# A change to a kernel

A Trainium2 kernel in Tile for eight cores. Each change is traced through the code before it is run; then its result is given, and at the end why.

## The inputs

From the reference program:

~~~python
kernel_name = 'mk_cond_resid_d1_seqx_r2_4806c4'
_drawn_inputs = setup_float32
def setup_float32(seed: int=0):
    np.random.seed(seed)
    _w = jnp.asarray
    def _rec_inputs():
        import jax
        import jax.numpy as jnp
        _rk = jax.random.key(0)
        x = 0.000341 + 1 * jax.random.normal(jax.random.fold_in(_rk, 1), (4, 1024, 512), jnp.float32)
        _lenS = 1024 - jax.random.randint(jax.random.fold_in(_rk, 7), (4,), 0, max(1, 1024 // 4) + 1, jnp.int32)
        _lenS2 = 1024 - jax.random.randint(jax.random.fold_in(_rk, 8), (4,), 0, max(1, 1024 // 4) + 1, jnp.int32)
        cond_512 = -0.003599 + 1.01223 * jax.random.normal(jax.random.fold_in(_rk, 11), (4, 256), jnp.float32)
        return (x, cond_512)
    x, cond_512 = _rec_inputs()
    def _L0_cond_setup():
        import jax, jax.numpy as jnp
        import numpy as np
        B, L, D = (8, 1024, 512)
        key = jax.random.key(0)
        k0, k1, k2, k3 = jax.random.split(key, 4)
        hidden0 = jax.random.normal(k0, (B, D // 2), dtype=jnp.float32)
        hidden1 = jax.random.normal(k1, (B, D // 2), dtype=jnp.float32)
        x = jax.random.normal(k2, (B, L, D), dtype=jnp.float32)
        W = jax.random.normal(k3, (3 * D, D), dtype=jnp.float32) * (1.0 / np.sqrt(3 * D))
        b = jnp.zeros((D,), dtype=jnp.float32)
        return {'hidden0': hidden0, 'hidden1': hidden1, 'x': x, 'W': W, 'b': b}
    _L0_cond_all = _L0_cond_setup()
    _L0_cond_in = {k: v for k, v in _L0_cond_all.items() if k in ('W', 'b')}
    del _L0_cond_all
    return {'x': x, 'cond_512': cond_512, 'L0_cond_W': _L0_cond_in['W'], 'L0_cond_b': _L0_cond_in['b']}
def setup_float32(seed=0):
    import zlib
    import numpy as np
    out = dict(_drawn_inputs(seed))
    spreads = {'L0_cond_b': (0.0, 0.1)}
    factors = {}
    for name, (base, spread) in spreads.items():
        noise = np.random.default_rng([zlib.crc32(name.encode()), seed]).standard_normal(out[name].shape)
        drawn = base * np.exp(spread * noise) if base else spread * noise
        out[name] = jnp.asarray(drawn.astype(out[name].dtype))
    for name, factor in factors.items():
        out[name] = (out[name] * factor).astype(out[name].dtype)
    return out
def setup_inputs():
    return {k: jnp.asarray(v).astype(jnp.bfloat16) for k, v in setup_float32(0).items()}
~~~

## The kernel

This version passes the check below.

~~~python
from concourse import bass, mybir
from concourse.libnrt import (
    PhysicalAddress,
    get_dma_mask_from_physical,
    logical_to_physical_core_id,
)
from concourse.masks import make_identity
BF = mybir.dt.bfloat16
F32 = mybir.dt.float32
ALU = mybir.AluOpType
AX = mybir.AxisListType
ET = mybir.EngineType
NB, L, D = 4, 1024, 512
H = D // 2
P = 128
XG = [[0], [1], [2], [3]]
BYJ = [True, False, False, False]
JGROUPS = [[0], [1], [2, 3], [4, 5], [6, 7]]
TGROUPS = [[0], [1], [2, 3], [4, 5], [6, 7]]
PAIRS = [[0, 1], [4, 5], [2, 3], [6, 7]]
def input_shard_spec():
    return {
        "x": (None, ("core_a", "core_b"), None),
        "cond_512": (None, ("core_a", "core_b")),
        "L0_cond_W": (None, "hbm"),
        "L0_cond_b": ("hbm",),
    }
def _phys(arm, rank):
    return logical_to_physical_core_id(arm.logical - arm.logical % 8 + rank, arm.node_id_4)
def _mask(src, dst):
    return get_dma_mask_from_physical(src, dst)
def _popcount(m):
    return bin(m).count("1")
def kernel(tc, ins, outs):
    nc = tc.nc
    x, cond, W, b = ins["x"], ins["cond_512"], ins["L0_cond_W"], ins["L0_cond_b"]
    out = outs[0]
    nx = len(XG)
    slot_of = {}
    k = nx + 1
    for t in range(NB):
        for j in range(2) if BYJ[t] else [None]:
            for grp in JGROUPS if BYJ[t] else TGROUPS:
                if grp != [0]:
                    for r in grp:
                        slot_of[t, j, r] = k
                    k += 1
    nsems = k
    with (
        tc.tile_pool(name="const", bufs=1) as const,
        tc.tile_pool(name="work", bufs=1) as work,
        tc.tile_pool(name="psT", bufs=3, space=bass.MemoryType.PSUM) as psT,
        tc.tile_pool(name="psM", bufs=3, space=bass.MemoryType.PSUM) as psM,
        tc.tile_pool(name="psS", bufs=1, space=bass.MemoryType.PSUM) as psS,
        tc.manual_schedule(engines={ET.PE, ET.SP, ET.DVE, ET.Activation, ET.Pool}),
    ):
        xt = [const.tile([P, 2, D], BF, name=f"x{t}") for t in range(NB)]
        w2 = const.tile([P, 4, H], BF, name="w2")
        w1 = const.tile([P, 4, H], BF, name="w1")
        w3 = const.tile([64, 2, H], BF, name="w3")
        cT = const.tile([64, NB], BF, name="cT")
        bcol = const.tile([P, 2], BF, name="bcol")
        ones = const.tile([P, 1], BF, name="ones")
        junk = const.tile([P, 512], BF, name="junk")
        ident_t = const.tile([P, P], BF, name="ident")
        ident = ident_t[:]
        F = [4 * len(gr) + (2 * NB if i == 0 else 0) for i, gr in enumerate(XG)]
        PB = [const.tile([P, 4, 2, F[i]], F32, name=f"pb{i}") for i in range(nx)]
        pay = [const.tile([P, F[i]], F32, name=f"pay{i}") for i in range(nx)]
        O = [[const.tile([P, 2, 2, H], BF, name=f"o{t}_{g}") for g in range(4)] for t in range(NB)]
        def load_x(eng, t):
            eng.dma_start(out=xt[t][:], in_=x[t].rearrange("(p j) k -> p j k", j=2))
        load_x(nc.sync, 0)
        nc.gpsimd.dma_start(out=cT[:], in_=cond[:, :].rearrange("b k -> k b"), allow_slow_non_contiguous=True)
        nc.gpsimd.dma_start(out=bcol[:], in_=b[:].rearrange("(o p) -> p o", o=2), allow_slow_non_contiguous=True)
        with tc.collective(
            replica_groups=[list(range(8))],
            shared_outs=[p[:] for p in PB] + [o[:, :, 1, :] if g == 0 else o[:] for oo in O for g, o in enumerate(oo)],
            sems=nsems,
        ) as cc:
            LS = cc.sems[nx]
            for arm in tc.SwitchCoreId([ET.Activation], n=128):
                g = (arm.logical % 8) // 2
                nc.scalar.dma_start(
                    out=w3[:],
                    in_=W[2 * D : 3 * D, :].rearrange("(k q) n -> q k n", k=2)[64 * g : 64 * g + 64, :, :],
                )
            nc.sync.dma_start(out=w1[:], in_=W[0:D, :].rearrange("(c p) n -> p c n", p=P))
            nc.sync.dma_start(out=w2[:], in_=W[D : 2 * D, :].rearrange("(c p) n -> p c n", p=P))
            nc.vector.memset(junk[:], 0.0)
            nc.vector.memset(ident, 0.0)
            nc.vector.memset(ones[:], 1.0 / L)
            pid_v = nc.vector.partition_id()
            hv = pid_v % 2
            hcol = hv * H
            make_identity(nc, ident, nomemset=True)
            nc.vector.tensor_copy(xt[1][0:1, 0, 0:1], w3[0:1, 0, 0:1])
            for t in range(1, NB):
                load_x(nc.sync, t)
            def warm(n, k=512):
                for w in range(n):
                    wps = psM.tile([P, 512], F32, name="ps")
                    nc.tensor.matmul(wps[:, 0:k], lhsT=junk[:, 0:P], rhs=junk[:, 0:k], start=True, stop=True)
            xTs, pss, csTs, bTs, mts, late, css = {}, {}, {}, {}, {}, {}, {}
            pcs = const.tile([P, 2, NB], F32, name="pcs")
            def colsum(i):
                gr = XG[i]
                n = len(gr)
                cs = psS.tile([P, F[i]], F32, name="cs")
                for q, t in enumerate(gr):
                    for c in range(4):
                        for j in range(2):
                            nc.tensor.matmul(cs[:, c * n + q : c * n + q + 1], lhsT=xt[t][:, j, c * P : (c + 1) * P], rhs=ones[:], start=(j == 0), stop=(j == 1))
                if i == 0:
                    for oh in range(2):
                        for kk in range(2):
                            nc.tensor.matmul(
                                cs[:, 4 + NB * oh : 4 + NB * (oh + 1)], lhsT=w3[:, kk, oh * P : (oh + 1) * P], rhs=cT[:], start=(kk == 0), stop=(kk == 1)
                            )
                css[i] = cs
            def payload(i):
                nc.vector.tensor_copy(pay[i][:], css[i][:])
            def bcast(i):
                inc = cc.remote_dma_broadcast_einops(
                    PB[i][:].rearrange("p g h f -> p (g h) f"), pay[i][:], remote_sem=cc.sems[i], repeat="R p f -> S p R f", local_sem=LS
                )
                cc.wait_inc(cc.sems[i], inc, acquire=[PB[i][:]])
            def reduce(i):
                n = len(XG[i])
                csT = work.tile([P, 4, n], BF, name=f"csT{i}")
                with nc.allow_low_precision("mean feeds a bf16 matmul"):
                    nc.vector.tensor_reduce(
                        csT[:].rearrange("p c n -> p (c n)"), PB[i][:, :, 0, 0 : 4 * n].rearrange("p g f -> p f g"), axis=AX.X, op=ALU.add
                    )
                csTs[i] = csT
                if i == 0:
                    nc.vector.tensor_reduce(
                        pcs[:].rearrange("p a b -> p (a b)"),
                        PB[0][:, :, bass.ds(hv, 1), 4 : 4 + 2 * NB].rearrange("p g h f -> p (h f) g"),
                        axis=AX.X,
                        op=ALU.add,
                    )
                    nc.vector.tensor_tensor(pcs[:], pcs[:], bcol[:].unsqueeze(2).to_broadcast([P, 2, NB]), op=ALU.add)
            def bias(i):
                gr = XG[i]
                n = len(gr)
                csT = csTs[i]
                pbT = psS.tile([P, 2, n], F32, name="pbT")
                for oh in range(2):
                    for c in range(4):
                        nc.tensor.matmul(pbT[:, oh, :], lhsT=w2[:, c, oh * P : (oh + 1) * P], rhs=csT[:, c, :], start=(c == 0), stop=(c == 3))
                bT = work.tile([P, 2, n], BF, name=f"bT{i}")
                nc.vector.tensor_tensor(bT[:], pbT[:], pcs[:, :, gr[0] : gr[0] + n], op=ALU.add)
                bTs[i] = bT
            def transp(t, j):
                if j == 0:
                    xTs[t] = work.tile([P, 4, 2, P], BF, name=f"xT{t}")
                tp = psT.tile([P, 4, P], BF, name="tp")
                for c in range(4):
                    nc.tensor.transpose(tp[:, c, :], xt[t][:, j, c * P : (c + 1) * P], ident)
                late[t, j] = tp
            def unload(t, j):
                if j == 0:
                    nc.vector.tensor_copy(xTs[t][:, :, j, :], late[t, j][:])
                else:
                    nc.scalar.copy(xTs[t][:, :, j, :], late[t, j][:])
            def main(t, j, cs=(0, 1, 2, 3)):
                if 0 in cs:
                    pss[t, j] = psM.tile([P, 512], F32, name="ps")
                ps = pss[t, j]
                for c in cs:
                    nc.tensor.matmul(ps[:, 0:H], lhsT=xTs[t][:, c, j, :], rhs=w1[:, c, :], start=(c == 0), stop=False)
            def finish(t, j):
                i = [k for k, gr in enumerate(XG) if t in gr][0]
                q = XG[i].index(t)
                if j == 0:
                    mts[t] = O[t][0][:, :, 0, :]
                ps = pss[t, j]
                for oh in range(2):
                    nc.tensor.matmul(
                        ps[:, oh * P : (oh + 1) * P], lhsT=bTs[i][:, oh, q : q + 1].to_broadcast([P, P]), rhs=ident, start=False, stop=(oh == 1)
                    )
            def emit(t, j):
                ps = pss[t, j]
                nc.vector.scalar_tensor_tensor(mts[t][:, j, :], ps[:, 0:H], 0.0, xt[t][:, j, bass.ds(hcol, H)], op0=ALU.max, op1=ALU.add)
            def ship(t, part=None):
                js = slice(0, 2) if part is None else slice(part, part + 1)
                for arm in tc.SwitchCoreId([ET.Pool], n=128):
                    r = arm.logical % 8
                    if r == 0:
                        continue
                    dst = _phys(arm, 0)
                    pa = PhysicalAddress.from_phys(dst)
                    cc.remote_dma_fused(
                        [
                            bass.RemoteDMATransfer(
                                dma_engine_mask=_mask(arm.pa.phys, dst),
                                pieces=[
                                    (
                                        [bass.Src(mts[t][:, jj, :])],
                                        [bass.Dst(O[t][r // 2][:, jj, r % 2, :], rid=pa.rid, pnc=pa.pnc, write_sem=cc.sems[slot_of[t, part, r]].sem)],
                                    )
                                    for jj in range(js.start, js.stop)
                                ],
                            )
                        ],
                        local_sem=LS,
                    )
            def stores():
                order = [(0, [0], 0), (0, [0], 1), (0, [1], 0), (0, [2, 3], 0), (0, [4, 5], 0)]
                order += [(0, [1], 1), (0, [4, 5], 1), (0, [6, 7], 0), (0, [2, 3], 1), (0, [6, 7], 1)]
                for t in range(1, NB):
                    order += [(t, grp, None) for grp in PAIRS]
                for arm in tc.SwitchCoreId([ET.Pool, ET.SP], n=128):
                    r = arm.logical % 8
                    me = arm.pa.phys
                    sent = nx * nc.gpsimd.remote_dma_broadcast_local_sem_inc
                    if r == 0:
                        for k, (t, grp, j) in enumerate(order):
                            js = slice(0, 2) if j is None else slice(j, j + 1)
                            eng = nc.sync
                            g = grp[0] // 2
                            if grp != [0]:
                                src = grp if grp[0] else grp[1:]
                                tot = sum(_popcount(_mask(_phys(arm, s), me)) for s in src)
                                h = slice(src[0] % 2, 2)
                                cc.wait_inc(cc.sems[slot_of[t, j, src[0]]], tot, acquire=[O[t][g][:, js, h, :]])
                            rows = out[t, g * 256 : (g + 1) * 256, :].rearrange("(p j) n -> p j n", j=2)[:, js, :]
                            if grp == [0]:
                                eng.dma_start(out=rows[:, :, 0:H], in_=mts[t][:, js, :])
                            elif len(grp) == 1:
                                h = grp[0] % 2
                                eng.dma_start(out=rows[:, :, h * H : (h + 1) * H], in_=O[t][g][:, js, h, :])
                            else:
                                eng.dma_start(out=rows, in_=O[t][g][:, js].rearrange("p j h n -> p j (h n)"))
                    else:
                        sent += sum(2 if bj else 1 for bj in BYJ) * _popcount(_mask(me, _phys(arm, 0)))
                    cc.wait_inc(LS, sent, acquire_for_writing=[p[:] for p in pay] + ([mts[u] for u in range(NB)] if r else []), block_collective=True)
            warm(5)
            warm(1, 128)
            colsum(0)
            payload(0)
            bcast(0)
            transp(0, 0)
            unload(0, 0)
            transp(0, 1)
            unload(0, 1)
            warm(2, 128)
            main(0, 0, (0,))
            reduce(0)
            bias(0)
            main(0, 0, (1, 2, 3))
            finish(0, 0)
            emit(0, 0)
            main(0, 1)
            colsum(1)
            payload(1)
            finish(0, 1)
            emit(0, 1)
            ship(0, 0)
            bcast(1)
            ship(0, 1)
            transp(1, 0)
            unload(1, 0)
            transp(1, 1)
            unload(1, 1)
            colsum(2)
            payload(2)
            bcast(2)
            transp(2, 0)
            main(1, 0, (0, 1))
            reduce(1)
            bias(1)
            main(1, 0, (2, 3))
            main(1, 1, (0, 1))
            finish(1, 0)
            emit(1, 0)
            main(1, 1, (2, 3))
            finish(1, 1)
            emit(1, 1)
            ship(1)
            unload(2, 0)
            transp(2, 1)
            unload(2, 1)
            reduce(2)
            bias(2)
            main(2, 0)
            colsum(3)
            finish(2, 0)
            emit(2, 0)
            payload(3)
            bcast(3)
            main(2, 1)
            finish(2, 1)
            emit(2, 1)
            ship(2)
            transp(3, 0)
            unload(3, 0)
            transp(3, 1)
            unload(3, 1)
            reduce(3)
            bias(3)
            main(3, 0)
            finish(3, 0)
            emit(3, 0)
            main(3, 1)
            finish(3, 1)
            emit(3, 1)
            ship(3)
            stores()
~~~

## The check

Each version is built for the chip and then run in the instruction-level simulator with its race detector on. The run must end, and the outputs must be finite and agree with the reference within bounds. A version can fail by a data race, a semaphore race, a deadlock, NaN or inf, wrong values, a read of memory that it has not written, or a refusal by the build. The simulator fills memory that was never written with NaN and refuses most reads of bytes that still belong to an earlier tile. Tile gives a tile its slot at its first write; tiles of one tag take their slots in the order in which the code first writes them, while other ready work may be reordered; a deadlock over slots is found when the kernel is built.

## Change 1, to the kernel above

~~~diff
--- before.py
+++ after.py
@@ -36,16 +36,7 @@
     x, cond, W, b = ins["x"], ins["cond_512"], ins["L0_cond_W"], ins["L0_cond_b"]
     out = outs[0]
     nx = len(XG)
-    slot_of = {}
-    k = nx + 1
-    for t in range(NB):
-        for j in range(2) if BYJ[t] else [None]:
-            for grp in JGROUPS if BYJ[t] else TGROUPS:
-                if grp != [0]:
-                    for r in grp:
-                        slot_of[t, j, r] = k
-                    k += 1
-    nsems = k
+    nsems = nx + 1 + 7
     with (
         tc.tile_pool(name="const", bufs=1) as const,
         tc.tile_pool(name="work", bufs=1) as work,
@@ -198,7 +189,7 @@
                                 pieces=[
                                     (
                                         [bass.Src(mts[t][:, jj, :])],
-                                        [bass.Dst(O[t][r // 2][:, jj, r % 2, :], rid=pa.rid, pnc=pa.pnc, write_sem=cc.sems[slot_of[t, part, r]].sem)],
+                                        [bass.Dst(O[t][r // 2][:, jj, r % 2, :], rid=pa.rid, pnc=pa.pnc, write_sem=cc.sems[nx + r].sem)],
                                     )
                                     for jj in range(js.start, js.stop)
                                 ],
@@ -222,9 +213,8 @@
                             g = grp[0] // 2
                             if grp != [0]:
                                 src = grp if grp[0] else grp[1:]
-                                tot = sum(_popcount(_mask(_phys(arm, s), me)) for s in src)
-                                h = slice(src[0] % 2, 2)
-                                cc.wait_inc(cc.sems[slot_of[t, j, src[0]]], tot, acquire=[O[t][g][:, js, h, :]])
+                                for s in src:
+                                    cc.wait_inc(cc.sems[nx + s], _popcount(_mask(_phys(arm, s), me)), acquire=[O[t][g][:, js, s % 2, :]])
                             rows = out[t, g * 256 : (g + 1) * 256, :].rearrange("(p j) n -> p j n", j=2)[:, js, :]
                             if grp == [0]:
                                 eng.dma_start(out=rows[:, :, 0:H], in_=mts[t][:, js, :])
~~~

### Trace

1. The diff in order.
 - Hunk 1 removes `slot_of` and sets `nsems = nx + 1 + 7`.
 - Hunk 2 changes the `write_sem` in `ship` to `cc.sems[nx + r]`, one semaphore per sending core.
 - Hunk 3 replaces one `wait_inc` per group in `stores` by one per source, on `cc.sems[nx + s]`, with that source's popcount and half of `O[t][g]`.
 - No tile, tag, bank or PSUM shape changes.

2. Indices. `nx` is 4, because `XG` has four groups. Broadcasts use `cc.sems[0]` to `cc.sems[3]`, and `LS = cc.sems[nx]` is index 4. Sender r in 1..7 takes index 5..11, and `nsems` is 12, so the top index is 11. Nothing collides with `LS` or the broadcasts. The old count was 5 + 2·4 + 3·4 = 25, so the new one is smaller. No remaining line reads `slot_of`: its two uses, in `ship` and `stores`, are both replaced. This part is sound.

3. Acquired regions. For group [2, 3] the two waits acquire `O[t][1][:, js, 0, :]` and `O[t][1][:, js, 1, :]`; together they are what `h = slice(0, 2)` covered. For [0, 1] in `PAIRS`, `src` is `grp[1:]` = [1], and half 1 of `O[t][0]` is acquired, which lies inside the registered `o[:, :, 1, :]`. For `grp == [1]`, `src` is [1] and the half is 1. The writer targets `O[t][r // 2][:, jj, r % 2, :]`, the same bytes. Coverage is complete.

4. Counts over the whole run. Each sender r calls `ship(0, 0)`, `ship(0, 1)`, `ship(1)`, `ship(2)` and `ship(3)`: five transfers, all to `cc.sems[nx + r]` on core 0. Each adds m = popcount of its mask, as the untouched count for the old slots has it. The total is 5m.
 Waits on core 0 for s = 1: entries (0,[1],0), (0,[1],1), then [0,1] for t = 1, 2, 3. That is five waits of m. For s = 2 and 3: (0,[2,3],0), (0,[2,3],1), then three. For s = 4 and 5: (0,[4,5],0), (0,[4,5],1), three. For s = 6 and 7: likewise. Increments equal waits, so with increments all arriving no wait starves. No deadlock follows from the totals.

5. Order of waits against sends. For every source the waits run j0, j1, t1, t2, t3, and the sends on Pool run in the same order. Is the k-th wait therefore tied to the k-th transfer? It would be if the semaphore could reach k·m only by the first k transfers landing whole. The next steps test that.

6. What separates one ship from the next on a sender. `ship(0, 0)` needs `emit(0, 0)`, and `ship(0, 1)` needs `emit(0, 1)`; between them the code has `bcast(1)`. None of these waits until the first transfer has landed on core 0. The only wait on `LS` is the last line of `stores`, after all five ships. Nothing goes back from core 0 to the sender about `O[0]` either. The broadcast waits on `cc.sems[i]` concern `PB`, issued by each core's own `bcast`. `bcast(1)` and the other broadcasts depend on `payload(i)`, not on the arrival of `O[0]`. So transfers 1 and 2 of one sender, and later ones, can be in flight together.

7. What one increment means. The count is `_popcount(_mask(...))`, so each engine named in the mask contributes one increment for its share. The Trainium skill's DMA page says that engines finish independently, that when two DMAs in flight share one semaphore the wait for the earlier one can pass because early engine completions of the later one fill the count, and that one semaphore per in-flight slot is needed. Nothing orders DMAs across engines.
 With m = 2 as an example: engine A finishes its shares of `ship(0, 0)` and `ship(0, 1)`, giving 2, while engine B still writes its share of `ship(0, 0)`. The first wait of 2 passes. Core 0 then stores `O[0][g][:, 0:1, h, :]` with B's share not landed.

8. Could one engine per mask close this? With m = 1, on a chip the strongly ordered increment lands only after every earlier write of that engine, so there the k-th count would imply the k-th transfer. The body of `get_dma_mask_from_physical` is not printed. The code counts the mask's bits everywhere instead of using 1, which points at masks of several engines. With several bits the question of step 5 is answered no.

9. Middle and last trips. The wait for t = 1 needs the cumulative 3m, and the increments of `ship(2)` can help fill it. Before `ship(2)`, reduction 2 needs every core's broadcast 2, which says nothing about a write to `O[1]`. The last wait, at 5m, needs everything, so only that one is exact. The first four waits per source each accept different sets of increments.

10. How it differs from the removed form. Each (t, j, group) had its own semaphore; two sources shared one, but the single wait took the sum of both, so only the full total could meet it. `LS` is shared likewise but is awaited once for the full sum at the end, so it is exact.

11. Weighing. Indices, regions and totals hold. The fault is that waits on `cc.sems[nx + s]` can be met by increments of a later ship of the same sender. The stale store behind it is a consequence that the same ambiguity produces, and the ambiguous wait is met first. A semaphore race is the forecast; the remaining doubt is the unseen width of the mask.

Verdict before the run: it fails with a semaphore race (chance of passing: 13 in 100).

### Result

The version failed with a semaphore race.

~~~text
concourse.bass_interp.WorkerRaceCondition: Worker process crashed during simulation: 1 (exit code 1)
Worker 1 raised bass_rust.SemaphoreRace: SP (I-5850) waits for semaphore $106 collective_5_88 >= 16, which can be met by core 1 (I-388) (incremented it to 16) and also by core 1 (I-837) (incremented it to 64): on hardware the wait may pass after either.
~~~

## Trying a fix

Steps 6 and 7 found this: SP's wait for 16, one transfer from core 1, can be met by I-388 (to 16) or a later transfer's I-837 (to 64). Only the five-transfer total is unambiguous, so every sender's semaphore gets one wait for it.

~~~diff
--- before.py
+++ after.py
@@ -208,12 +208,11 @@
                     sent = nx * nc.gpsimd.remote_dma_broadcast_local_sem_inc
                     if r == 0:
+                        for s in range(1, 8):
+                            tot = sum(2 if bj else 1 for bj in BYJ) * _popcount(_mask(_phys(arm, s), me))
+                            cc.wait_inc(cc.sems[nx + s], tot, acquire=[o[s // 2][:, :, s % 2, :] for o in O])
                         for k, (t, grp, j) in enumerate(order):
                             js = slice(0, 2) if j is None else slice(j, j + 1)
                             eng = nc.sync
                             g = grp[0] // 2
-                            if grp != [0]:
-                                src = grp if grp[0] else grp[1:]
-                                for s in src:
-                                    cc.wait_inc(cc.sems[nx + s], _popcount(_mask(_phys(arm, s), me)), acquire=[O[t][g][:, js, s % 2, :]])
                             rows = out[t, g * 256 : (g + 1) * 256, :].rearrange("(p j) n -> p j n", j=2)[:, js, :]
                             if grp == [0]:
~~~

Each sender makes five transfers of 16 increments, so a wait for 80 passes only when all have landed, whichever comes last. The acquired halves cover every remote byte stored and leave out core 0's own half of O[t][0]. Core 0 calls no ship and the senders wait for nothing from its stores, so no cycle appears. The remaining risk is an error hidden behind the first, or the list of four regions in one acquire. Chance of passing: 88 in 100.

The patched version passed the check.

The run confirms that one wait per sender for its five-transfer total passes the check; on a chip it was not run. It cures the fault and keeps one semaphore per sender, but orders more than the data need: a remote half sent by `ship(0, 0)` is now stored after its sender's `ship(3)` has landed too, so that overlap is lost. The forecast's "16 increments" is printed for core 1 alone; the patch computes each sender's own count. Core 0 does call `ship`, but its arm meets `continue` and sends nothing.

## Why change 1 failed

The rule is that a wait must not be meetable both by the increment meant for it and by a later one that is ordered neither after the wait nor after the increments it counted. Before the change each (t, j, group) had its own slot in `slot_of`, awaited once for the full sum over its sources, so no later ship could add to an awaited count.

On a chip this can do harm too. The Trainium skill's DMA page says that early engine completions of a later DMA can fill the count of an earlier one on a shared semaphore, with stale reads observed on trn2. With a count of 16 from several engines, the store could send unlanded bytes of `O`. That this kernel does so was not run.

The trace in hindsight. Steps 6 and 7 decided it and hold: successive ships of one sender can overlap, and their increments share one count. Step 8 rested on the unprinted mask function; the wait for >= 16 points to a mask of several bits for core 1. Step 7's m = 2 was only an example, the real count being 16. The message pairs the increment to 16 with the one to 64, the fourth ship's, where step 7 used the second; step 9 covers later ships in general. Step 9 also called the wait at 5m the only exact one, and the patched version passed with just that wait for each sender. The trace named the stale store as a consequence; the patched version lacks it, since each sender's full total is awaited before its halves are stored.

To carry over. When a change lets several transfers share a semaphore with several waits, check for each wait whether every increment it does not count is ordered after the wait or after the increments it counts. Matching totals and matching order do not tie a wait to its transfer.
